# A change to a kernel

A Trainium2 kernel in Tile for eight cores. Each change is traced through the code before it is run; then its result is given, and at the end why.

## The inputs

From the reference program:

~~~python
kernel_name = 'mk_cond_seq_d1_seqx_r4_0dc797'
~~~

The reference program's inputs, by name, type and shape, before any split over the cores:

~~~text
x: bfloat16 [32, 64, 288]
cond_1152: bfloat16 [32, 288]
L0_cond_w_adaln: bfloat16 [288, 1728]
L0_cond_b_adaln: bfloat16 [1728]
L0_cond_w_qkv: bfloat16 [288, 864]
L0_cond_b_qkv: bfloat16 [864]
L0_cond_w_proj: bfloat16 [288, 288]
L0_cond_b_proj: bfloat16 [288]
L0_cond_w_gate: bfloat16 [288, 4]
L0_cond_w1: bfloat16 [4, 288, 1152]
L0_cond_b1: bfloat16 [4, 1152]
L0_cond_w2: bfloat16 [4, 1152, 288]
L0_cond_b2: bfloat16 [4, 288]
~~~

## The kernel

This version passes the check below.

~~~python
import concourse.bass as bass
import concourse.tile as tile
from concourse import mybir
from concourse.kernels.custom_comms.operand import get_peer_info
from concourse.libnrt import ArmIdentity
from concourse.masks import make_identity
F32 = mybir.dt.float32
BF16 = mybir.dt.bfloat16
ALU = mybir.AluOpType
ACTF = mybir.ActivationFunctionType
AX = mybir.AxisListType
ENG = mybir.EngineType
C = 288
KC = 96
NH = 16
HD = 18
NE = 4
H = 1152
NCH = H // 128
EPS = 1e-6
def input_shard_spec():
    return {
        "x": (("core_a", "core_b", "hbm"), None, None),
        "cond_1152": (("core_a", "core_b", "hbm"), None),
    }
def free_ap(ap, dims):
    return bass.AP(ap.tensor, ap.offset, [list(ap.ap[0])] + [list(d) for d in dims])
def rows(k):
    return KC + 1 if k == 2 else KC
def kernel(tc: tile.TileContext, ins: dict, outs: list) -> None:
    nc = tc.nc
    x_d, cond_d = ins["x"], ins["cond_1152"]
    wa_d, ba_d = ins["L0_cond_w_adaln"], ins["L0_cond_b_adaln"]
    wq_d, bq_d = ins["L0_cond_w_qkv"], ins["L0_cond_b_qkv"]
    wp_d, bp_d = ins["L0_cond_w_proj"], ins["L0_cond_b_proj"]
    wg_d = ins["L0_cond_w_gate"]
    w1_d, b1_d = ins["L0_cond_w1"], ins["L0_cond_b1"]
    w2_d, b2_d = ins["L0_cond_w2"], ins["L0_cond_b2"]
    out = outs[0]
    groups = [list(range(8))]
    TT = range(2)
    def split(ap):
        return ap.rearrange("(k p) n -> p k n", p=KC)
    with (
        tc.sbuf_pool(name="const", bufs=1) as cp,
        tc.sbuf_pool(name="work", bufs=2) as wk,
        tc.sbuf_pool(name="hid", bufs=2) as hp,
        tc.psum_pool(name="psA", bufs=3) as psA,
        tc.psum_pool(name="psS", bufs=1) as psS,
        tc.psum_pool(name="psW", bufs=1) as psW,
    ):
        cond = cp.tile([4, C], BF16, name="cond")
        nc.scalar.dma_start(out=cond[:], in_=cond_d[:, :])
        x_sb = cp.tile([128, 2, C], BF16, name="x_sb")
        nc.sync.dma_start(
            out=x_sb[:],
            in_=x_d.rearrange("b n c -> (b n) c").rearrange("(t p) c -> p t c", p=128),
        )
        wa = cp.tile([KC + 1, 3, 6 * C], BF16, name="wa")
        wq = cp.tile([KC + 1, 3, 3 * C], BF16, name="wq")
        wp = cp.tile([KC + 1, 3, C], BF16, name="wp")
        wg = cp.tile([128, 3, NE], BF16, name="wg")
        b2 = cp.tile([128, C], BF16, name="b2")
        b1r = cp.tile([NE * NCH, 128], BF16, name="b1r")
        w1 = [cp.tile([128, 2, H], BF16, name=f"w1_{e}") for e in range(NE)]
        w1r = cp.tile([128, NE, 2, 128], BF16, name="w1r")
        w1s = cp.tile([128, 128], BF16, name="w1s")
        w2 = [cp.tile([128, NCH, C], BF16, name=f"w2_{e}") for e in range(NE)]
        nc.sync.dma_start(out=wa[0:KC, :, 0 : 2 * C], in_=split(wa_d[:, 0 : 2 * C]))
        nc.scalar.dma_start(out=wq[0:KC], in_=split(wq_d[:, :]))
        nc.sync.dma_start(out=wa[KC : KC + 1, 2, :], in_=ba_d[:].unsqueeze(0))
        nc.sync.dma_start(out=wq[KC : KC + 1, 2, :], in_=bq_d[:].unsqueeze(0))
        nc.sync.dma_start(out=wa[0:KC, :, 2 * C : 6 * C], in_=split(wa_d[:, 2 * C : 6 * C]))
        nc.sync.dma_start(out=wp[0:KC], in_=split(wp_d[:, :]))
        nc.sync.dma_start(out=wp[KC : KC + 1, 2, :], in_=bp_d[:].unsqueeze(0))
        warm = cp.tile([128, 128], BF16, name="warm")
        nc.vector.memset(warm[:], 0.0)
        ident = cp.tile([128, 128], BF16, name="ident")
        make_identity(nc, ident[:])
        nhalf = cp.tile([128, 1], F32, name="nhalf")
        nc.gpsimd.memset(nhalf[:], -0.5)
        hT = cp.tile([KC + 1, 3, 256], BF16, name="hT")
        oT = cp.tile([KC + 1, 3, 256], BF16, name="oT")
        nT = cp.tile([128, 3, 256], BF16, name="nT")
        sT = cp.tile([KC + 1, 3, 4], BF16, name="sT")
        for z in (sT, hT, oT):
            nc.vector.memset(z[KC : KC + 1, 2, :], 1.0)
        vaug = cp.tile([128, 4, NH, HD + 1], BF16, name="vaug")
        nc.gpsimd.memset(vaug[:, :, :, HD : HD + 1], 1.0)
        nc.vector.memset(wg[:], 0.0)
        nc.vector.memset(b2[:], 0.0)
        cwp = [cp.tile([128, 128], BF16, name=f"cwp{t}") for t in TT]
        l8 = [cp.tile([128, 8], F32, name=f"l8_{t}") for t in TT]
        for t in TT:
            nc.vector.memset(cwp[t][:], 0.0)
            nc.vector.memset(l8[t][:], -3e38)
        for e in range(NE):
            nc.sync.dma_start(out=w1[e][:], in_=w1_d[e, 0:256, :].rearrange("(k p) n -> p k n", p=128))
            if e == 0:
                for i in range(4):
                    for jj in range(2):
                        c0 = jj * 512 + i * 128
                        nc.sync.dma_start(
                            out=w1r[32 * i : 32 * i + 32, :, jj, :],
                            in_=w1_d[:, 256:288, c0 : c0 + 128].rearrange("e r c -> r e c"),
                        )
                for f in range(NE):
                    nc.sync.dma_start(out=w1s[32 * f : 32 * f + 32, :], in_=w1_d[f, 256:288, 1024:1152])
                nc.sync.dma_start(out=wg[:, 0:2, :], in_=wg_d[0:256, :].rearrange("(k p) n -> p k n", p=128))
                nc.sync.dma_start(out=wg[0:32, 2, :], in_=wg_d[256:288, :])
                nc.sync.dma_start(out=b1r[:], in_=b1_d.rearrange("e (j c) -> (e j) c", c=128))
                nc.sync.dma_start(out=b2[0:NE, :], in_=b2_d[:, :])
            nc.sync.dma_start(out=w2[e][:], in_=w2_d[e].rearrange("(k p) n -> p k n", p=128))
        every = [cp.tile([128, 8, C], BF16, name=f"every{t}") for t in TT]
        res = [cp.tile([128, C], BF16, name=f"res{t}") for t in TT]
        def bank(shape, dtype, name, tag="big"):
            return {"b": psA, "w": psW}.get(tag[0], psS).tile(shape, dtype, name=name, tag=tag)
        def keep_warm(n):
            wps = bank([128, 128], F32, "wps", "w")
            for _ in range(n):
                nc.tensor.matmul(wps[:], lhsT=warm[:], rhs=warm[:], start=True, stop=True)
        def mod_cols(name, P, wcol):
            ps = psA.tile([P, 2, 3, 4], F32, name=name, tag="big")
            for q in range(2):
                for cc in range(3):
                    for k in range(3):
                        nc.tensor.matmul(
                            ps[:, q, cc, :],
                            lhsT=wcol(q, cc, k),
                            rhs=sT[0 : rows(k), k, :],
                            start=(k == 0),
                            stop=(k == 2),
                        )
            sh = cp.tile([P, 3, 4], F32, name=name + "_sh")
            sc = cp.tile([P, 3, 4], F32, name=name + "_sc")
            nc.vector.tensor_scalar(sc[:], ps[:, 1], 1.0, None, op0=ALU.add)
            nc.vector.tensor_copy(sh[:], ps[:, 0])
            return sh, sc
        def layernorm_stats(src, tag, between=None):
            st = wk.tile([128, 6], F32, name="st_" + tag, tag="st_" + tag)
            nc.vector.bn_stats(st[:], src)
            mv = wk.tile([128, 2], F32, name="mv_" + tag, tag="mv_" + tag)
            nc.vector.bn_aggr(mv[:], st[:])
            if between is not None:
                between()
            ve = wk.tile([128, 1], F32, name="ve_" + tag, tag="ve_" + tag)
            nc.vector.tensor_scalar(ve[:], mv[:, 1:2], EPS, None, op0=ALU.add)
            rs = wk.tile([128, 1], F32, name="rs_" + tag, tag="rs_" + tag)
            nc.gpsimd.tensor_tensor(rs[:], ve[:], nhalf[:], op=ALU.pow)
            return mv, rs
        def layernorm_apply(src, stats, tag, wide):
            mv, rs = stats
            xh = wk.tile([128, 384 if wide else C], BF16, name="xh_" + tag, tag="xh_" + tag)
            nc.vector.tensor_scalar(xh[:, 0:C], src, mv[:, 0:1], rs[:], op0=ALU.subtract, op1=ALU.mult)
            if wide:
                nc.vector.tensor_copy(
                    xh[:, C:384].rearrange("p (r c) -> p r c", r=3),
                    xh[:, 256:C].unsqueeze(1).broadcast_to([128, 3, 32]),
                )
            return xh
        def transposed(src, kc=KC, tag="big"):
            ps = bank([kc, 3, 128], BF16, "tp", tag)
            for k in range(3):
                nc.tensor.transpose(ps[:, k, :], src[:, k * kc : (k + 1) * kc], ident[:])
            return ps
        def transposed2(src, kc, tags):
            pa = bank([kc, 2, 128], BF16, "tpa", tags[0])
            pb = bank([kc, 1, 128], BF16, "tpb", tags[1])
            for k in (2, 0, 1):
                o = pb[:, 0] if k == 2 else pa[:, k]
                nc.tensor.transpose(o, src[:, k * kc : (k + 1) * kc], ident[:])
            return pa, pb
        def modulate(ps, t, dst, sh, sc):
            kc = sh.shape[0]
            pa, pb = ps
            for k in (2, 0, 1):
                for b in range(2):
                    o = dst[0:kc, k, t * 128 + b * 64 : t * 128 + b * 64 + 64]
                    i = (pb[:, 0] if k == 2 else pa[:, k])[:, b * 64 : b * 64 + 64]
                    c, h = sc[:, k, 2 * t + b : 2 * t + b + 1], sh[:, k, 2 * t + b : 2 * t + b + 1]
                    if k == 2:
                        nc.scalar.activation(o, i, ACTF.Identity, scale=c, bias=h)
                    else:
                        nc.vector.tensor_scalar(o, i, c, h, op0=ALU.mult, op1=ALU.add)
        x1 = [cp.tile([128, C], F32, name=f"x1_{t}") for t in TT]
        gm = [cp.tile([128, 2, C], F32, name=f"gm{t}") for t in TT]
        cols = [slice(t * 128, (t + 1) * 128) for t in TT]
        wqp = cp.tile([KC + 1, 3, 2 * NH * 32], BF16, name="wqp")
        def repack(k, copy):
            copy(
                wqp[0 : rows(k), k].rearrange("p (h d) -> p h d", d=32),
                free_ap(wq[0 : rows(k), k, 0:1], [[HD, 2 * NH], [1, 32]]),
            )
        srep = cp.tile([KC + 1, 3, 4, 64], BF16, name="srep")
        wam = cp.tile([KC + 1, 3, 2, 4, 32], BF16, name="wam")
        b1c = cp.tile([128, NE * NCH], F32, name="b1c")
        qk = {}
        gps_ = []
        vps, sps_, P, pps, PT, ops_, oS, n2, pj_, tg_ = {}, {}, {}, {}, {}, {}, {}, {}, {}, {}
        def project_qk(t, part, copy):
            ps = psA.tile([128, 4, 128], F32, name="qk", tag="big")
            for g in range(4):
                c0 = part * 512 + g * 128
                for k in range(3):
                    nc.tensor.matmul(
                        ps[:, g, :],
                        lhsT=wqp[0 : rows(k), k, c0 : c0 + 128],
                        rhs=hT[0 : rows(k), k, cols[t]],
                        start=(k == 0),
                        stop=(k == 2),
                    )
            dst = wk.tile([128, 4, 128], BF16, name=f"qk{part}", tag=f"qk{part}")
            if copy is None:
                nc.scalar.copy(dst[:, 0:2], ps[:, 0:2])
                nc.vector.tensor_copy(dst[:, 2:4], ps[:, 2:4])
            else:
                copy(dst[:], ps[:])
            qk[t, part] = dst
        for i in range(4):
            P[i] = cp.tile([128, 2, 4, 64], BF16, name=f"P{i}")
        negm = wk.tile([128, 4, 8], BF16, name="negm")
        def scores(t):
            if t == 0:
                for i in range(4):
                    sps_[i] = psS.tile([128, 2, 4, 64], F32, name=f"s{i}", tag=f"s{i}")
            for g in range(4):
                for i in range(4):
                    for bb in range(2):
                        nc.tensor.matmul(
                            sps_[i][64 * bb : 64 * bb + 64, t, g, :],
                            lhsT=qk[t, 0][32 * i : 32 * i + HD, g, 64 * bb : 64 * bb + 64],
                            rhs=qk[t, 1][32 * i : 32 * i + HD, g, 64 * bb : 64 * bb + 64],
                            start=(t == 0 and g == 0),
                            stop=False,
                            skip_group_check=True,
                            tile_position=(32 * i, 64 * bb),
                        )
        def row_max(i):
            nc.vector.tensor_reduce(
                negm[:, i, :], sps_[i][:].rearrange("p t g k -> p (t g) k"), axis=AX.X, op=ALU.max, negate=True
            )
        def softmax(i):
            nc.tensor.matmul(
                sps_[i][:].rearrange("p t g k -> p (t g) k"),
                lhsT=ident[:],
                rhs=negm[:, i, :].unsqueeze(2).broadcast_to([128, 8, 64]),
                start=False,
                stop=True,
                skip_group_check=True,
            )
            nc.scalar.activation(P[i][:], sps_[i][:], ACTF.Exp, scale=float(HD) ** -0.5)
        def values(b):
            ps = psA.tile([128, NH, HD], F32, name="vps", tag="big")
            for k in range(3):
                for dup in range(2):
                    nc.tensor.matmul(
                        ps[64 * dup : 64 * dup + 64].rearrange("p h d -> p (h d)"),
                        lhsT=hT[0 : rows(k), k, b * 64 : b * 64 + 64],
                        rhs=wq[0 : rows(k), k, 2 * C : 3 * C],
                        start=(k == 0),
                        stop=(k == 2),
                        tile_position=(0, 64 * dup),
                    )
            nc.scalar.copy(vaug[:, b, :, 0:HD], ps[:])
        def wcol2(q, cc, k):
            if cc < 2:
                c0 = (3 + q) * C + cc * 128
                return wa[0 : rows(k), k, c0 : c0 + 128]
            return wam[0 : rows(k), k, q].rearrange("p r c -> p (r c)")
        def gate_mod(t, q, copy):
            j = (2, 5)[q]
            ps = psA.tile([128, C], F32, name="gps", tag="big")
            for k in range(3):
                nc.tensor.matmul(
                    ps[:],
                    lhsT=srep[0 : rows(k), k, 2 * t : 2 * t + 2].rearrange("p b n -> p (b n)"),
                    rhs=wa[0 : rows(k), k, j * C : (j + 1) * C],
                    start=(k == 0),
                    stop=(k == 2),
                )
            if copy is None:
                gps_.append(ps)
            else:
                copy(gm[t][:, q], ps[:])
        def preload_gelu():
            d = wk.tile([1, 1], F32, name="d")
            nc.scalar.activation(d[:], warm[0:1, 0:1], ACTF.Gelu_apprx_tanh)
        for t in TT:
            PT[t] = wk.tile([128, 8, 128], BF16, name="PT", tag="PT")
        def flip(t, half):
            ps = bank([128, 4, 128], BF16, "pps", "big" if half == 0 else f"s{t}")
            pps[t, half] = ps
            for u in range(4):
                i, gp = 2 * half + u // 2, u % 2
                nc.tensor.transpose(
                    ps[:, u, :], P[i][:, t, 2 * gp : 2 * gp + 2, :].rearrange("p g k -> p (g k)"), ident[:]
                )
        def flip_copy(t, half, copy):
            copy(PT[t][:, 4 * half : 4 * half + 4], pps[t, half][:])
        def mix(t, half):
            if half == 0:
                ops_[t] = [
                    bank([128, 8, HD + 1], F32, f"ops{h2}", f"s{2 + h2}" if t == 0 else "big") for h2 in range(2)
                ]
            ops = ops_[t]
            for j in range(4 * half, 4 * half + 4):
                i, gp = j // 2, j % 2
                for h2 in range(2):
                    for bb in range(2):
                        nc.tensor.matmul(
                            ops[h2][64 * bb : 64 * bb + 64, j, :],
                            lhsT=PT[t][64 * h2 : 64 * h2 + 64, j, 64 * bb : 64 * bb + 64],
                            rhs=vaug[64 * h2 : 64 * h2 + 64, 2 * t + bb, 8 * gp + 4 * h2 + i, :],
                            start=True,
                            stop=True,
                            skip_group_check=True,
                            tile_position=(64 * h2, 64 * bb),
                        )
        def normalise(t):
            o_sb = wk.tile([128, NH, HD], BF16, name="o_sb", tag="o_sb")
            oS[t] = o_sb
            o_v = o_sb[:].rearrange("p (gp h2 i) d -> p h2 i gp d", gp=2, h2=2, i=4)
            ops = ops_[t]
            r = wk.tile([128, 2, 8, 1], F32, name="r", tag="r")
            for h2 in range(2):
                nc.vector.reciprocal(r[:, h2], ops[h2][:, :, HD : HD + 1])
            for h2 in range(2):
                nc.vector.tensor_tensor(
                    o_v[:, h2],
                    ops[h2][:, :, 0:HD].rearrange("p (i gp) d -> p i gp d", gp=2),
                    r[:, h2].rearrange("p (i gp) d -> p i gp d", gp=2).broadcast_to([128, 4, 2, HD]),
                    op=ALU.mult,
                )
        def turn(t):
            ps = transposed(oS[t][:].rearrange("p h d -> p (h d)"), KC, ("big", "s0")[t])
            nc.scalar.copy(oT[0:KC, :, cols[t]], ps[:])
        def project(t):
            pj = bank([128, C], F32, "pj", f"s{1 + t}")
            for k in range(3):
                nc.tensor.matmul(
                    pj[:],
                    lhsT=oT[0 : rows(k), k, cols[t]],
                    rhs=wp[0 : rows(k), k, :],
                    start=(k == 0),
                    stop=(k == 2),
                )
            pj_[t] = pj
        def residual(t):
            t2 = wk.tile([128, C], F32, name="t2", tag="t1")
            nc.vector.tensor_tensor(t2[:], pj_[t][:], gm[t][:, 0], op=ALU.mult)
            nc.vector.tensor_tensor(x1[t][:], t2[:], x_sb[:, t, :], op=ALU.add)
        cwT = [wk.tile([128, 128], BF16, name=f"cwT{t}", tag=f"cwT{t}") for t in TT]
        cwb = cp.tile([128, NE, 256], BF16, name="cwb")
        def logits(t):
            lg = bank([128, NE], F32, "lg", "w")
            for k in range(3):
                nc.tensor.matmul(lg[:], lhsT=nT[:, k, cols[t]], rhs=wg[:, k, :], start=(k == 0), stop=(k == 2))
            nc.vector.tensor_copy(l8[t][:, 0:NE], lg[:])
        def gates(t):
            l = l8[t]
            m8 = wk.tile([128, 8], F32, name="m8", tag="m8")
            nc.vector.max(m8[:], l[:])
            nm = wk.tile([128, 1], F32, name="nm", tag="nm")
            nc.vector.tensor_scalar(nm[:], m8[:, 0:1], m8[:, 1:2], -0.5, op0=ALU.add, op1=ALU.mult)
            tg = wk.tile([128, NE], F32, name="tg", tag="tg")
            nc.scalar.activation(tg[:], l[:, 0:NE], ACTF.Tanh, bias=nm[:])
            tg_[t] = m8, tg
        def weights(t):
            l = l8[t]
            m8, tg = tg_[t]
            nc.vector.tensor_scalar(tg[:], tg[:], 0.5, 0.5, op0=ALU.mult, op1=ALU.add)
            nc.vector.scalar_tensor_tensor(
                cwp[t][:, 0:NE], l[:, 0:NE], m8[:, 1:2], tg[:], op0=ALU.is_ge, op1=ALU.mult
            )
        def gate_rows(t, step):
            if step == 0:
                cps = bank([128, 128], BF16, "cps", "w")
                nc.tensor.transpose(cps[:], cwp[t][:], ident[:])
                nc.vector.tensor_copy(cwT[t][:], cps[:])
                return
            bps = psA.tile([128, NE, 128], F32, name="bps", tag="big")
            for e in range(NE):
                nc.tensor.matmul(
                    bps[:, e, :], lhsT=ident[:, e : e + 1].broadcast_to([128, 128]), rhs=cwT[t][:],
                    start=True, stop=True, skip_group_check=True,
                )
            nc.vector.tensor_copy(cwb[:, :, cols[t]], bps[:])
        def bias_cols():
            ps = psA.tile([128, NE * NCH], BF16, name="b1ps", tag="big")
            nc.tensor.transpose(ps[:], b1r[:], ident[0 : NE * NCH, 0 : NE * NCH])
            nc.vector.tensor_copy(b1c[:], ps[:])
        with tc.manual_schedule(engines={ENG.PE, ENG.DVE, ENG.Activation, ENG.Pool}):
            V, A = nc.vector.tensor_copy, nc.scalar.copy
            keep_warm(32)
            th = wk.tile([4, C], F32, name="th")
            nc.scalar.activation(th[:], cond[:], ACTF.Tanh, scale=0.5)
            sl = wk.tile([4, C], BF16, name="sl")
            st1 = [layernorm_stats(x_sb[:, 0, :], "a0")]
            nc.vector.scalar_tensor_tensor(sl[:], th[:], 1.0, cond[:], op0=ALU.add, op1=ALU.mult)
            slps = psA.tile([KC, 3, 4], BF16, name="slps", tag="big")
            for k in range(3):
                nc.tensor.transpose(slps[:, k, :], sl[:, k * KC : (k + 1) * KC], ident[0:4, 0:4])
            def halve():
                nc.vector.tensor_scalar(sT[0:KC], slps[:], 0.5, None, op0=ALU.mult)
            st1.append(layernorm_stats(x_sb[:, 1, :], "a1", halve))
            keep_warm(8)
            repack(0, A)
            xh1 = [layernorm_apply(x_sb[:, t, :], st1[t], f"a{t}", False) for t in TT]
            repack(2, nc.gpsimd.tensor_copy)
            repack(1, V)
            nc.gpsimd.tensor_copy(srep[0:KC], sT[0:KC].unsqueeze(3).broadcast_to([KC, 3, 4, 64]))
            nc.gpsimd.memset(srep[KC : KC + 1, 2], 1.0)
            for k in range(3):
                nc.gpsimd.tensor_copy(
                    wam[0 : rows(k), k],
                    free_ap(wa[0 : rows(k), k, 3 * C + 256 : 3 * C + 257], [[C, 2], [0, 4], [1, 32]]),
                )
            sh1, sc1 = mod_cols(
                "m1", KC, lambda q, cc, k: wa[0 : rows(k), k, q * C + cc * KC : q * C + (cc + 1) * KC]
            )
            tp = [transposed2(xh1[t], KC, (f"s{2 * t}", f"s{2 * t + 1}")) for t in TT]
            for t in TT:
                modulate(tp[t], t, hT, sh1, sc1)
            keep_warm(18)
            project_qk(0, 0, A)
            project_qk(0, 1, V)
            project_qk(1, 0, A)
            keep_warm(2)
            scores(0)
            project_qk(1, 1, A)
            values(0)
            keep_warm(4)
            scores(1)
            values(1)
            for i in range(4):
                row_max(i)
            softmax(0)
            values(2)
            softmax(1)
            keep_warm(6)
            softmax(2)
            for t in TT:
                flip(t, 0)
            flip_copy(0, 0, V)
            flip_copy(1, 0, V)
            softmax(3)
            values(3)
            gate_mod(0, 0, None)
            for t in TT:
                flip(t, 1)
            flip_copy(0, 1, V)
            flip_copy(1, 1, A)
            A(gm[0][:, 0], gps_.pop()[:])
            mix(0, 0)
            mix(0, 1)
            sh2, sc2 = mod_cols("m2", 128, wcol2)
            mix(1, 0)
            mix(1, 1)
            normalise(0)
            normalise(1)
            gate_mod(1, 0, None)
            keep_warm(8)
            turn(0)
            A(gm[1][:, 0], gps_.pop()[:])
            keep_warm(8)
            turn(1)
            preload_gelu()
            project(0)
            residual(0)
            st2 = {0: layernorm_stats(x1[0][:], "b0")}
            bias_cols()
            keep_warm(4)
            project(1)
            residual(1)
            n2[0] = layernorm_apply(x1[0][:], st2[0], "b0", True)
            st2[1] = layernorm_stats(x1[1][:], "b1")
            gate_mod(0, 1, A)
            gate_mod(1, 1, A)
            keep_warm(20)
            tp2 = transposed2(n2[0], 128, ("s3", "s0"))
            modulate(tp2, 0, nT, sh2, sc2)
            n2[1] = layernorm_apply(x1[1][:], st2[1], "b1", True)
            keep_warm(18)
        with tc.collective(replica_groups=groups, shared_outs=[every[0][:], every[1][:]], sems=2) as cc:
            def octet(e):
                return [(e, j, j % 4, j // 4) for j in range(8)]
            plan = [
                (octet(0), 0, 128),
                (octet(0), 128, 256),
                (octet(1), 0, 256),
                (octet(2), 0, 256),
                (octet(3), 0, 256),
                ([(e, 8, e, 0) for e in range(NE)], 0, 256),
            ]
            def hidden(group, hooks={}):
                units, c0, c1 = group
                n = c1 - c0
                slots = max(u[3] for u in units) + 1
                banks = [psS.tile([128, slots, n], F32, name=f"hps{i}", tag=f"s{i}") for i in range(4)]
                for e, j, i, s_ in units:
                    lhsT = w1s[32 * i : 32 * i + 32, :] if j == 8 else w1r[32 * i : 32 * i + 32, e, s_, :]
                    nc.tensor.matmul(
                        banks[i][:, s_, :], lhsT=lhsT, rhs=nT[32 * i : 32 * i + 32, 2, c0:c1],
                        start=(s_ == 0), stop=False, skip_group_check=True, tile_position=(32 * i, 0),
                    )
                hs = [hp.tile([128, slots, n], BF16, name=f"hs{i}", tag=f"hs{i}") for i in range(4)]
                if -1 in hooks:
                    hooks[-1]()
                for b_ in range(4):
                    mine = [u for u in units if u[2] == b_]
                    for e, j, i, s_ in mine:
                        for k in range(2):
                            nc.tensor.matmul(
                                banks[i][:, s_, :], lhsT=w1[e][:, k, j * 128 : (j + 1) * 128], rhs=nT[:, k, c0:c1],
                                start=False, stop=(k == 1), skip_group_check=True,
                            )
                    for e, j, i, s_ in mine:
                        g = e * NCH + j
                        nc.scalar.activation(
                            hs[i][:, s_, :], banks[i][:, s_, :], ACTF.Gelu_apprx_tanh, bias=b1c[:, g : g + 1]
                        )
                    if b_ in hooks:
                        hooks[b_]()
                return hs
            def weigh(group, hs):
                units, c0, c1 = group
                n = c1 - c0
                slots = max(u[3] for u in units) + 1
                hw = [hp.tile([128, slots, n], BF16, name=f"hw{i}", tag=f"hw{i}") for i in range(4)]
                for e, j, i, s_ in units:
                    if s_ == slots - 1:
                        nc.vector.tensor_tensor(
                            hw[i][:], hs[i][:], cwb[:, e : e + 1, c0:c1].broadcast_to([128, slots, n]), op=ALU.mult
                        )
                return {(e, j): hw[i][:, s_, :] for e, j, i, s_ in units}
            acc = []
            left = [NE * NCH, NE * NCH]
            def expert_out(t, group, got):
                units, c0, c1 = group
                if not (c0 <= 128 * t < c1):
                    return
                o0 = 128 * t - c0
                for e, j, i, s_ in sorted(units, key=lambda u: (u[2], u[3])):
                    left[t] -= 1
                    nc.tensor.matmul(
                        acc[t][:], lhsT=got[e, j][:, o0 : o0 + 128], rhs=w2[e][:, j, :],
                        start=False, stop=(left[t] == 0),
                    )
            def finish(t):
                tmp = wk.tile([128, C], F32, name="tmp", tag="tmp")
                nc.vector.tensor_tensor(tmp[:], acc[t][:], gm[t][:, 1], op=ALU.mult)
                nc.vector.tensor_tensor(res[t][:], tmp[:], x1[t][:], op=ALU.add)
            arms = {int(a.logical): a for a in (ArmIdentity(k, n=128) for k in range(128))}
            out_v = out.rearrange("b n c -> (b n) c").rearrange("(r t p) c -> p r t c", r=8, t=2)
            def send(t):
                for arm in tc.SwitchCoreId([ENG.Pool, ENG.SP], n=128):
                    rank = arm.logical % 8
                    root = arms[arm.logical - rank]
                    if rank != 0:
                        peer = get_peer_info(arm.pa, root.pa)
                        cc.remote_dma(
                            every[t][:, rank, :],
                            res[t][:],
                            remote_sem=cc.sems[t],
                            pid=peer.peer_pid,
                            routing_id=peer.peer_routing_id,
                            dma_engine_mask=peer.peer_dma_mask,
                        )
                    else:
                        total = 0
                        for r in range(1, 8):
                            src = arms[arm.logical + r]
                            total += bin(get_peer_info(src.pa, arm.pa).peer_dma_mask).count("1")
                        if t == 0:
                            cc.wait_entry_barrier(synchronizes=[every[0][:], every[1][:]])
                        nc.sync.dma_start(out=out_v[:, 0, t, :], in_=res[t][:])
                        cc.wait_inc(cc.sems[t], total, acquire=[every[t][:]])
                        nc.sync.dma_start(out=out_v[:, 1:8, t, :], in_=every[t][:, 1:8, :])
            def open_acc(t):
                a_ = psA.tile([128, C], F32, name=f"acc{t}", tag="big")
                nc.tensor.matmul(a_[:], lhsT=cwT[t][:], rhs=b2[:], start=True, stop=False)
                acc.append(a_)
            V = nc.vector.tensor_copy
            with tc.manual_schedule(engines={ENG.PE, ENG.DVE, ENG.Activation}):
                tp2 = [None]
                def flip_second():
                    tp2[0] = transposed2(n2[1], 128, ("big", "big"))
                logits(0)
                def second():
                    flip_second()
                    weights(0)
                    modulate(tp2[0], 1, nT, sh2, sc2)
                hs = [hidden(plan[0], {-1: lambda: gates(0), 0: second})]
                gate_rows(0, 0)
                keep_warm(10)
                gate_rows(0, 1)
                logits(1)
                hs.append(hidden(plan[1], {-1: lambda: gates(1)}))
                got = [weigh(plan[0], hs[0])]
                weights(1)
                open_acc(0)
                expert_out(0, plan[0], got[0])
                gate_rows(1, 0)
                gate_rows(1, 1)
                open_acc(1)
                got.append(weigh(plan[1], hs[1]))
                for n in range(2, 6):
                    h = hidden(plan[n])
                    got.append(weigh(plan[n], h))
                    for t in TT:
                        if n < 5:
                            expert_out(t, plan[n - 1], got[n - 1])
                for t in TT:
                    for n in (4, 5):
                        expert_out(t, plan[n], got[n])
                    finish(t)
                    send(t)
~~~

## The check

Each version is built for the chip and then run in the instruction-level simulator with its race detector on. The run must end, and the outputs must be finite and agree with the reference within bounds. A version can fail by a data race, a semaphore race, a deadlock, NaN or inf, wrong values, a read of memory that it has not written, or a refusal by the build. The simulator fills memory that was never written with NaN and refuses most reads of bytes that still belong to an earlier tile. Tile gives a tile its slot at its first write; tiles of one tag take their slots in the order in which the code first writes them, while other ready work may be reordered; a deadlock over slots is found when the kernel is built.

## Change 1, to the kernel above

~~~diff
--- before.py
+++ after.py
@@ -61,14 +61,17 @@
         wp = cp.tile([KC + 1, 3, C], BF16, name="wp")
         wg = cp.tile([128, 3, NE], BF16, name="wg")
         b2 = cp.tile([128, C], BF16, name="b2")
+        b1q = cp.tile([128, 2, 2, 128], BF16, name="b1q")
+        ones = cp.tile([128, 128], BF16, name="ones")
+        nc.vector.memset(ones[:], 1.0)
         b1r = cp.tile([NE * NCH, 128], BF16, name="b1r")
         w1 = [cp.tile([128, 2, H], BF16, name=f"w1_{e}") for e in range(NE)]
         w1r = cp.tile([128, NE, 2, 128], BF16, name="w1r")
         w1s = cp.tile([128, 128], BF16, name="w1s")
         w2 = [cp.tile([128, NCH, C], BF16, name=f"w2_{e}") for e in range(NE)]
+        nc.scalar.dma_start(out=wa[KC : KC + 1, 2, :], in_=ba_d[:].unsqueeze(0))
         nc.sync.dma_start(out=wa[0:KC, :, 0 : 2 * C], in_=split(wa_d[:, 0 : 2 * C]))
-        nc.scalar.dma_start(out=wq[0:KC], in_=split(wq_d[:, :]))
-        nc.sync.dma_start(out=wa[KC : KC + 1, 2, :], in_=ba_d[:].unsqueeze(0))
+        nc.sync.dma_start(out=wq[0:KC], in_=split(wq_d[:, :]))
         nc.sync.dma_start(out=wq[KC : KC + 1, 2, :], in_=bq_d[:].unsqueeze(0))
         nc.sync.dma_start(out=wa[0:KC, :, 2 * C : 6 * C], in_=split(wa_d[:, 2 * C : 6 * C]))
         nc.sync.dma_start(out=wp[0:KC], in_=split(wp_d[:, :]))
@@ -104,6 +107,11 @@
                             out=w1r[32 * i : 32 * i + 32, :, jj, :],
                             in_=w1_d[:, 256:288, c0 : c0 + 128].rearrange("e r c -> r e c"),
                         )
+                for i in range(4):
+                    nc.sync.dma_start(
+                        out=b1q[32 * i : 32 * i + 1],
+                        in_=b1_d[0:2, 0:1024].rearrange("e (jj i c) -> i e jj c", jj=2, i=4)[i : i + 1],
+                    )
                 for f in range(NE):
                     nc.sync.dma_start(out=w1s[32 * f : 32 * f + 32, :], in_=w1_d[f, 256:288, 1024:1152])
                 nc.sync.dma_start(out=wg[:, 0:2, :], in_=wg_d[0:256, :].rearrange("(k p) n -> p k n", p=128))
@@ -137,8 +145,12 @@
             nc.vector.tensor_copy(sh[:], ps[:, 0])
             return sh, sc
         def layernorm_stats(src, tag, between=None):
+            return layernorm_end(layernorm_begin(src, tag), tag, between)
+        def layernorm_begin(src, tag):
             st = wk.tile([128, 6], F32, name="st_" + tag, tag="st_" + tag)
             nc.vector.bn_stats(st[:], src)
+            return st
+        def layernorm_end(st, tag, between=None):
             mv = wk.tile([128, 2], F32, name="mv_" + tag, tag="mv_" + tag)
             nc.vector.bn_aggr(mv[:], st[:])
             if between is not None:
@@ -288,7 +300,7 @@
         for t in TT:
             PT[t] = wk.tile([128, 8, 128], BF16, name="PT", tag="PT")
         def flip(t, half):
-            ps = bank([128, 4, 128], BF16, "pps", "big" if half == 0 else f"s{t}")
+            ps = bank([128, 4, 128], BF16, "pps", f"s{2 * half + t}")
             pps[t, half] = ps
             for u in range(4):
                 i, gp = 2 * half + u // 2, u % 2
@@ -300,7 +312,7 @@
         def mix(t, half):
             if half == 0:
                 ops_[t] = [
-                    bank([128, 8, HD + 1], F32, f"ops{h2}", f"s{2 + h2}" if t == 0 else "big") for h2 in range(2)
+                    bank([128, 8, HD + 1], F32, f"ops{h2}", ("big", "s1", "s3")[t * (1 + h2)]) for h2 in range(2)
                 ]
             ops = ops_[t]
             for j in range(4 * half, 4 * half + 4):
@@ -332,10 +344,10 @@
                     op=ALU.mult,
                 )
         def turn(t):
-            ps = transposed(oS[t][:].rearrange("p h d -> p (h d)"), KC, ("big", "s0")[t])
+            ps = transposed(oS[t][:].rearrange("p h d -> p (h d)"), KC, ("s0", "s1")[t])
             nc.scalar.copy(oT[0:KC, :, cols[t]], ps[:])
         def project(t):
-            pj = bank([128, C], F32, "pj", f"s{1 + t}")
+            pj = bank([128, C], F32, "pj", ("s2", "big")[t])
             for k in range(3):
                 nc.tensor.matmul(
                     pj[:],
@@ -425,69 +437,63 @@
             project_qk(0, 0, A)
             project_qk(0, 1, V)
             project_qk(1, 0, A)
-            keep_warm(2)
             scores(0)
             project_qk(1, 1, A)
             values(0)
-            keep_warm(4)
             scores(1)
-            values(1)
             for i in range(4):
                 row_max(i)
+            values(1)
+            sh2, sc2 = mod_cols("m2", 128, wcol2)
             softmax(0)
             values(2)
             softmax(1)
-            keep_warm(6)
+            gate_mod(0, 0, None)
             softmax(2)
+            softmax(3)
             for t in TT:
                 flip(t, 0)
             flip_copy(0, 0, V)
-            flip_copy(1, 0, V)
-            softmax(3)
+            flip(0, 1)
+            flip_copy(0, 1, V)
             values(3)
-            gate_mod(0, 0, None)
-            for t in TT:
-                flip(t, 1)
-            flip_copy(0, 1, V)
+            A(gm[0][:, 0], gps_.pop()[:])
+            flip(1, 1)
+            flip_copy(1, 0, A)
             flip_copy(1, 1, A)
-            A(gm[0][:, 0], gps_.pop()[:])
             mix(0, 0)
             mix(0, 1)
-            sh2, sc2 = mod_cols("m2", 128, wcol2)
+            normalise(0)
+            gate_mod(1, 0, None)
+            turn(0)
             mix(1, 0)
             mix(1, 1)
-            normalise(0)
+            A(gm[1][:, 0], gps_.pop()[:])
             normalise(1)
-            gate_mod(1, 0, None)
-            keep_warm(8)
-            turn(0)
-            A(gm[1][:, 0], gps_.pop()[:])
-            keep_warm(8)
-            turn(1)
+            project(0)
             preload_gelu()
-            project(0)
             residual(0)
             st2 = {0: layernorm_stats(x1[0][:], "b0")}
             bias_cols()
-            keep_warm(4)
+            turn(1)
             project(1)
             residual(1)
             n2[0] = layernorm_apply(x1[0][:], st2[0], "b0", True)
-            st2[1] = layernorm_stats(x1[1][:], "b1")
             gate_mod(0, 1, A)
             gate_mod(1, 1, A)
             keep_warm(20)
             tp2 = transposed2(n2[0], 128, ("s3", "s0"))
+            bn1 = layernorm_begin(x1[1][:], "b1")
             modulate(tp2, 0, nT, sh2, sc2)
-            n2[1] = layernorm_apply(x1[1][:], st2[1], "b1", True)
             keep_warm(18)
         with tc.collective(replica_groups=groups, shared_outs=[every[0][:], every[1][:]], sems=2) as cc:
             def octet(e):
                 return [(e, j, j % 4, j // 4) for j in range(8)]
             plan = [
                 (octet(0), 0, 128),
+                (octet(1), 0, 128),
                 (octet(0), 128, 256),
-                (octet(1), 0, 256),
+                (octet(1), 128, 256),
                 (octet(2), 0, 256),
                 (octet(3), 0, 256),
                 ([(e, 8, e, 0) for e in range(NE)], 0, 256),
@@ -497,11 +503,18 @@
                 n = c1 - c0
                 slots = max(u[3] for u in units) + 1
                 banks = [psS.tile([128, slots, n], F32, name=f"hps{i}", tag=f"s{i}") for i in range(4)]
+                early = n == 128
+                if early:
+                    for e, j, i, s_ in units:
+                        nc.tensor.matmul(
+                            banks[i][:, s_, :], lhsT=b1q[32 * i : 32 * i + 1, e, s_, :], rhs=ones[32 * i : 32 * i + 1, :],
+                            start=(s_ == 0), stop=False, skip_group_check=True, tile_position=(32 * i, 0),
+                        )
                 for e, j, i, s_ in units:
                     lhsT = w1s[32 * i : 32 * i + 32, :] if j == 8 else w1r[32 * i : 32 * i + 32, e, s_, :]
                     nc.tensor.matmul(
                         banks[i][:, s_, :], lhsT=lhsT, rhs=nT[32 * i : 32 * i + 32, 2, c0:c1],
-                        start=(s_ == 0), stop=False, skip_group_check=True, tile_position=(32 * i, 0),
+                        start=(s_ == 0 and not early), stop=False, skip_group_check=True, tile_position=(32 * i, 0),
                     )
                 hs = [hp.tile([128, slots, n], BF16, name=f"hs{i}", tag=f"hs{i}") for i in range(4)]
                 if -1 in hooks:
@@ -514,7 +527,9 @@
                                 banks[i][:, s_, :], lhsT=w1[e][:, k, j * 128 : (j + 1) * 128], rhs=nT[:, k, c0:c1],
                                 start=False, stop=(k == 1), skip_group_check=True,
                             )
-                    for e, j, i, s_ in mine:
+                    if early:
+                        nc.scalar.activation(hs[b_][:], banks[b_][:], ACTF.Gelu_apprx_tanh)
+                    for e, j, i, s_ in mine if not early else ():
                         g = e * NCH + j
                         nc.scalar.activation(
                             hs[i][:, s_, :], banks[i][:, s_, :], ACTF.Gelu_apprx_tanh, bias=b1c[:, g : g + 1]
@@ -586,32 +601,41 @@
                 def flip_second():
                     tp2[0] = transposed2(n2[1], 128, ("big", "big"))
                 logits(0)
-                def second():
-                    flip_second()
-                    weights(0)
-                    modulate(tp2[0], 1, nT, sh2, sc2)
-                hs = [hidden(plan[0], {-1: lambda: gates(0), 0: second})]
+                hs = [hidden(plan[0], {1: lambda: gates(0)})]
+                st2[1] = layernorm_end(bn1, "b1")
+                weights(0)
                 gate_rows(0, 0)
-                keep_warm(10)
-                gate_rows(0, 1)
-                logits(1)
-                hs.append(hidden(plan[1], {-1: lambda: gates(1)}))
+                n2[1] = layernorm_apply(x1[1][:], st2[1], "b1", True)
+                hs.append(hidden(plan[1], {0: lambda: gate_rows(0, 1), 2: flip_second}))
+                modulate(tp2[0], 1, nT, sh2, sc2)
                 got = [weigh(plan[0], hs[0])]
-                weights(1)
                 open_acc(0)
                 expert_out(0, plan[0], got[0])
+                logits(1)
+                got.append(weigh(plan[1], hs[1]))
+                hs.append(hidden(plan[2], {0: lambda: gates(1)}))
+                weights(1)
                 gate_rows(1, 0)
+                expert_out(0, plan[1], got[1])
                 gate_rows(1, 1)
+                hs.append(hidden(plan[3]))
                 open_acc(1)
-                got.append(weigh(plan[1], hs[1]))
-                for n in range(2, 6):
+                for n in (2, 3):
+                    got.append(weigh(plan[n], hs[n]))
+                expert_out(1, plan[2], got[2])
+                for n in (4, 5, 6):
                     h = hidden(plan[n])
                     got.append(weigh(plan[n], h))
-                    for t in TT:
-                        if n < 5:
-                            expert_out(t, plan[n - 1], got[n - 1])
-                for t in TT:
-                    for n in (4, 5):
-                        expert_out(t, plan[n], got[n])
-                    finish(t)
-                    send(t)
+                    if n == 4:
+                        expert_out(1, plan[3], got[3])
+                    else:
+                        expert_out(0, plan[n - 1], got[n - 1])
+                        if n == 6:
+                            expert_out(0, plan[6], got[6])
+                            finish(0)
+                            send(0)
+                            expert_out(1, plan[4], got[4])
+                expert_out(1, plan[5], got[5])
+                expert_out(1, plan[6], got[6])
+                finish(1)
+                send(1)
~~~

### Trace

1. The diff, in order.
   - New SBUF tiles `b1q` [128,2,2,128] BF16 and `ones` [128,128] BF16, with a memset of `ones`.
   - The `ba_d` row moves to the scalar queue and `wq` to the sync queue.
   - Four DMAs fill `b1q` rows 0, 32, 64, 96.
   - `layernorm_stats` is split into begin and end.
   - PSUM tags change for `flip`, `mix`, `turn` and `project`.
   - The attention order changes, and `mod_cols("m2")` moves earlier.
   - `plan` grows from six groups to seven: octets 0 and 1 are each cut into two halves of 128.
   - `hidden` gains an `early` path that puts the bias in by matmul and uses one activation per bank.
   - The final schedule is rewritten: `hooks`, `weigh` and `expert_out` order, with `finish(0)`/`send(0)` before the second half of t=1. It touches tags `hs{i}`, `hw{i}` (pool `hid`, bufs=2), `big`, `w`, `s0`..`s3`.

2. New tiles. Growth per partition is 1024 bytes plus 256 bytes, which is small. Who writes `b1q` before it is read? The DMA with `[i : i + 1]` writes partition 32*i from `b1_d[0:2, 0:1024]`, viewed as `i e jj c`, so entry [e, jj] is chunk j = jj*4 + i. `octet` uses i = j % 4 and slot j // 4, so e=0, j=5 reads partition 32, slot 1, chunk 5. Only rows 32*i are read, and `ones` is wholly memset. The data is right.

3. Moved DMAs. `wa[KC]` and `wq` are still written whole; only the queue differs, and Tile places the waits from the accesses. This closes.

4. Early bias matmuls. Bank i holds [128,2,128] F32, 1024 bytes, in one 2 KiB bank. Does the start flag lose a slot? `start=(s_ == 0)` runs for j=0..3, one per bank, and clears that bank's bits. j=4..7 then meet clear bits and overwrite slot 1. The `w1r` matmuls now have `start=(s_ == 0 and not early)`, which is False, so they add. The Trainium skill's PSUM page gives this rule: `first_mm` clears the bits of the whole bank on the quadrants the matmul writes, and a later matmul adds only where the bit is set. Each bank takes one row tile, 32*i. For plans 4 to 6 the old path remains and `b1c` supplies the bias. K=1 operands start at 32*i, matching `tile_position`. Closed.

5. The `early` activation `hs[b_][:], banks[b_][:]` covers both slots, and `mine` for bank b_ is exactly j=b_ and j=b_+4. Both have their `stop` matmuls before it. No value is missing.

6. Attention tags. The `flip` tags are s0 (0,0), s1 (1,0), s2 (0,1), s3 (1,1). All four `softmax` calls, which read the score banks, precede them. `mix(0)` takes two `big` banks. Does `gps` jam the three `psA` banks? `gate_mod(0,0,None)` holds one, `values(3)` another, and `gps_.pop()` copies before `mix(0,0)`. Then ops0, ops1 and the second `gps` make three; `turn(0)` takes s0, and `mix(1)` takes s1 and s3, whose `flip_copy` reads come earlier. `project(0)` takes s2 after `flip_copy(0,1)`. `turn(1)` takes s1 after `normalise(1)`; `project(1)` takes `big`. `tp2` takes s3 and s0, both already read. No wait runs backwards here.

7. Moved `mod_cols("m2")`. It reads `wam` and `sT`, both written earlier in the code by Pool and DVE. `layernorm_end(bn1, "b1")` runs after `bn_stats`, and `n2[1]` is written before `flip_second` at hook 2 of plan[1]. `modulate(tp2[0], 1, ...)` writes `nT` columns 128..255 before `logits(1)` and before plan[2] reads them. `gate_rows(0, 1)` writes `cwb` before `weigh(plan[0])`. The `psA` banks there are bps, tpa and tpb, then acc0, bps and acc1. Closed.

8. The `hs` slots. Tag `hs{i}` has two slots. `hidden(plan[2])` needs plan[0]'s tile, read by `weigh(plan[0])` earlier. `hidden(plan[3])` needs plan[1]'s, read by `weigh(plan[1])` earlier. Plans 4, 5 and 6 need plans 2, 3 and 4, each weighed before. Closed.

9. The `hw` slots. Each `weigh` writes all four `hw{i}`, including plan[6], where unit (e, 8, e, 0) has i = e. Do two slots per tag suffice? First trips:
   - `weigh(0)` takes slot 0 and `weigh(1)` slot 1, with `expert_out(0, plan[0])` between them.
   - `weigh(2)` takes slot 0; plan[0] has only t=0 and has been read.
   - `weigh(3)` takes slot 1; `expert_out(0, plan[1])` comes earlier in the code.

   Middle trip, n=4: `weigh(4)` takes slot 0, because `expert_out(1, plan[2])` stands just before the loop. Then `expert_out(1, plan[3])` frees slot 1. At n=5, `weigh(5)` takes slot 1, and afterwards only `expert_out(0, plan[4])` runs.

10. Last trip, n=6. `got.append(weigh(plan[n], h))` needs a third live tile of each `hw{i}`. Has plan[4] been released? It spans columns 0..256, so both t=0 and t=1 read it. The t=1 reader is `expert_out(1, plan[4], got[4])`, written after `send(0)` in the same trip. Plan[5] is no freer: its t=0 reader is `expert_out(0, plan[n - 1], got[n - 1])` after this `weigh`, and its t=1 reader comes after the loop. So the DVE multiply for plan[6] waits for PE to finish `expert_out(1, plan[4])`.

11. Can PE reach that reader? `tc.manual_schedule(engines={ENG.PE, ENG.DVE, ENG.Activation})` keeps PE in code order. Before it stands `expert_out(0, plan[6], got[6])`, whose `lhsT=got[e, j]` is the output of that same `weigh(6)`. DVE waits for PE's later read, and PE waits for DVE's write. The cycle is closed. The base version never had more than two live: it weighed plan[5] after plan[3] was fully read, then consumed plans 4 and 5.

12. `finish` and `send`. `left` starts at 36 per t: plans 0, 1, 4, 5, 6 give 8+8+8+8+4 for t=0, and plans 2, 3, 4, 5, 6 give the same for t=1. The counts agree, and `send(0)` still precedes `send(1)`.

13. Weighing. The numbers, start flags and PSUM tags hold. The fault that remains is the third `hw{i}` tile against two slots: it depends on no timing and is met when slots are assigned. The forecast is a slot deadlock found at the build.

Verdict before the run: it deadlocks (chance of passing: 4 in 100).

### Result

The version deadlocked.

~~~text
concourse.bass_interp.DeadlockException: Deadlock detected!
Tile hw0_1219 (needed by I-1223, InstTensorTensor from kernel.py::547) is waiting for a slot of tag 'hw0' (without tag= or offset=, a tile's tag is its name) of pool 'hid' (bufs=2); all of that tag's slots are held by hw0_1123, hw0_1179.
If the tiles on a line above must be live at the same time, raise bufs= for their tag or give some of them another tag.
Core 0, ins I-1224, InstTensorTensor from kernel.py::547 deadlocked waiting for instruction I-1223, InstTensorTensor from kernel.py::547 to start in instruction I-1224
Core 0, ins I-1225, InstTensorTensor from kernel.py::547 deadlocked waiting for instruction I-1224, InstTensorTensor from kernel.py::547 to start in instruction I-1225
Core 0, ins I-1235, InstMatmult from kernel.py::560 deadlocked waiting for instruction I-1223, InstTensorTensor from kernel.py::547 to complete in instruction I-1235
Core 0, ins I-1236, InstMatmult from kernel.py::560 deadlocked waiting for instruction I-1224, InstTensorTensor from kernel.py::547 to complete in instruction I-1236
Core 0, ins I-1236, InstMatmult from kernel.py::560 deadlocked waiting for instruction I-1235, InstMatmult from kernel.py::560 to start in instruction I-1236
Core 0, ins I-1237, InstMatmult from kernel.py::560 deadlocked waiting for instruction I-1236, InstMatmult from kernel.py::560 to start in instruction I-1237
Core 0, ins I-1238, InstMatmult from kernel.py::560 deadlocked wai
~~~

## Trying a fix

Trace steps 10 and 11 found this fault: `hw0_1219` is the tile of `plan[6]`, while `hw0_1123` and `hw0_1179`, those of `plan[4]` and `plan[5]`, hold both slots. I-1223 is its multiply and I-1235 a matmul waiting on it. A third slot is needed; the early `send(0)` stays.

~~~diff
--- before.py
+++ after.py
@@ -45,5 +45,5 @@
         tc.sbuf_pool(name="const", bufs=1) as cp,
         tc.sbuf_pool(name="work", bufs=2) as wk,
-        tc.sbuf_pool(name="hid", bufs=2) as hp,
+        tc.sbuf_pool(name="hid", bufs=3) as hp,
         tc.psum_pool(name="psA", bufs=3) as psA,
         tc.psum_pool(name="psS", bufs=1) as psS,
~~~

With three slots, the `plan[6]` tile takes the one left by `plan[3]`, whose last reader stands in trip n=4, before either waiting engine reaches trip n=6. At most three `hw{i}` tiles are then live. The eight `hs` and `hw` tags grow by 1 KiB each, 8 KiB per partition, on roughly 130 KiB in use. PSUM tags and order are untouched. A race or wrong value hidden behind the deadlock is the remaining risk. Chance of passing: 90 in 100.

The patched version passed the check.

The pass confirms that a third slot breaks the cycle in the check; the patched version was not run on a chip. The patch cures the fault for the check. It adds no order and keeps the whole change, the early `send(0)` included. It gives up 8 KiB per partition, half of it for third `hs{i}` slots that this fault did not call for. The try calls a third slot needed, which holds only while the order of the lines is kept. Moving `expert_out(1, plan[4], got[4])` to before `weigh(plan[6])` would also leave at most two live `hw{i}` tiles and keep `send(0)` ahead of the t=1 readers of `plan[5]` and `plan[6]`; that version was not run. The try's figure of roughly 130 KiB is low: the printed tiles come to about 141 KiB per partition before the patch, and 8 KiB more still fits in the roughly 208 KiB that the Trainium skill's SBUF page gives as usable.

## Why change 1 failed

The deciding rule comes from the message: a tile waits while all slots of its tag are held. A slot comes free only after the last use of its tile, wherever in the code that use stands. Before the change these lines were safe because plan[3] was read fully before `weigh(plan[5])`, which left only the tiles of plans 4 and 5 live at the end.

On a chip. The build stops while the instructions are being ordered, so no program exists and nothing reaches a chip.

The trace in hindsight. The trace's forecast was right and rests on the right cause; steps 10 and 11 decided it. The 36 units per t in step 12, the single PSUM bank for each pair of chunks in step 4 and the two-slot history of steps 8 and 9 hold when recounted. Step 1 is loose on `plan`: the kernel before the change already cut octet 0 into two halves, and only the cut of octet 1 is new, which is why six groups become seven. Step 3 is loose where it says that only the queue differs: the `ba_d` row is also issued earlier in the code, before the main part of `wa`, which is harmless because the two write different partitions. The patched version differs from the failing one only in `bufs=3`, so its pass also settles, for the check, the doubts closed about the early bias matmuls, the moved PSUM tags and the reordered normalisation.

To carry over. When a reorder moves a tile's last reader later or a new tile's first write earlier, as finishing one half of the output first can do, count the tiles of each tag, the new one included, that at each new first write still have a use to come or are read by that same instruction, and compare that count with the bufs of that tag. If it is larger, check whether the reader that would free a slot itself needs the new tile or data made from it, or stands, on an engine kept in code order, behind a user of the new tile.
